# A change to a kernel

A Trainium2 kernel in raw Bass. Each change is traced through the code before it is run; then its result is given, and at the end why.

## The inputs

From the reference program:

~~~python
kernel_name = 'mk_gnn_preln_d1_gnn_r64_88fd55'
~~~

The reference program's inputs, by name, type and shape:

~~~text
x: float32 [50000, 256]
src: int32 [12500]
dst: int32 [12500]
L0_gnn_Wq: float32 [256, 256]
L0_gnn_Wk: float32 [256, 256]
L0_gnn_Wv: float32 [256, 256]
L0_gnn_Wo_w: float32 [256, 256]
L0_gnn_Wo_b: float32 [256]
L0_gnn_ln1_g: float32 [256]
L0_gnn_ln1_b: float32 [256]
L0_gnn_ln2_g: float32 [256]
L0_gnn_ln2_b: float32 [256]
L0_gnn_ffn_w1: float32 [256, 512]
L0_gnn_ffn_b1: float32 [512]
L0_gnn_ffn_w2: float32 [512, 256]
L0_gnn_ffn_b2: float32 [256]
~~~

## The kernel

This version passes the check below. Parts that the changes do not touch are left out, as marked.

~~~python
import numpy as np
import concourse.bass as bass
from concourse import mybir
from contextlib import ExitStack
N, E, D, H, F = 50000, 12500, 256, 8, 512
P = 128
KD = D // P
KF = F // P
HD = D // H
SCALE = HD ** -0.5
LN_EPS = 1e-5
SUM_EPS = 1e-8
GT = 4
GR = GT * P
EG = -(-E // GR)
# ... lines 16 to 18 left out
NG = -(-N // GR)
NFILL = 2 * EG
FR = -(-N // (P * NFILL))
NP = P * NFILL * FR
# ... lines 23 to 29 left out
class Step:
    def __init__(self, c, i=None, unroll=1):
        self.c, self.i, self.unroll = c, i, unroll
    def __add__(self, d):
        return Step(self.c + d, self.i, self.unroll)
    def exists(self, n):
        return self.i is not None or 0 <= self.c < n
    def times(self, k, extra=0):
        return k * self.c + extra if self.i is None else self.i * (k * self.unroll) + (k * self.c + extra)
    def after(self, k):
        assert self.i is None or self.c >= k
        return self.c >= k
    def use(self, ring, k=1, extra=0):
        c = self.c // ring + 1
        return k * c + extra if self.i is None else self.i * (k * (self.unroll // ring)) + (k * c + extra)
# ... lines 45 to 52 left out
def hold(engine, semaphore, value, passed):
    engine.wait_ge(semaphore, value)
    engine.sem_inc(passed, 1)
def score_stage(nc, x, ends_cols, wq, wk, wv, wo_b, vt, score_dram, agg_dram):
    with ExitStack() as ctx:
        def sb(name, shape, dt=f32):
            return ctx.enter_context(nc.sbuf_tensor(name, shape, dt))
        def sem(name):
            return ctx.enter_context(nc.semaphore(name))
        ident = sb("a_ident", [P, P])
# ... lines 63 to 69 left out
        stats = sb("a_stats", [P, 2, 2, GT, 6])
        mv = sb("a_mv", [P, 2, 2, GT, 2])
        veps = sb("a_veps", [P, 2, 2, GT])
        rstd = sb("a_rstd", [P, 2, 2, GT])
        nmean = sb("a_nmean", [P, 2, 2, GT])
        nmr = sb("a_nmr", [P, 2, 2, GT])
        mhalf = sb("a_mhalf", [P, 2, GT])
# ... lines 77 to 83 left out
        T = ctx.enter_context(nc.psum_tensor("a_T", [P, KD, GR], f32))
# ... lines 85 to 87 left out
        S = ctx.enter_context(nc.psum_tensor("a_S", [P, GR], f32))
# ... lines 89 to 92 left out
        stats_done, mv_done, veps_done, rstd_done, nmr_done = (
            sem("a_stats_done"), sem("a_mv_done"), sem("a_veps_done"), sem("a_rstd_done"), sem("a_nmr_done"))
        h_done = [sem("a_hd_done"), sem("a_hs_done")]
        t_done = [sem("a_td_done"), sem("a_ts_done")]
        hi_done = [sem("a_hid_done"), sem("a_his_done")]
        lo_done = [sem("a_lod_done"), sem("a_los_done")]
# ... lines 99 to 101 left out
        stored = [sem(f"a_stored{r}") for r in range(2)]
        passed, pool_passed = sem("a_passed"), sem("a_pool_passed")
        FIRST, LO, HI = -4, 2, 2 + (EG - 6) // 4 * 4
        with nc.Block() as block:
# ... lines 106 to 110 left out
                def step(s):
                    if s.exists(EG):
                        sp.wait_ge(s_out, s.times(1, 1))
                        sp.dma_start(score_dram[:, bass.ds(s.times(GR), GR)], score[s.c % 2][:])\
                          .then_inc(stored[s.c % 2], 16)
# ... lines 116 to 162 left out
            def _(dve):
# ... lines 164 to 170 left out
                def step(s):
                    g = s + 2
                    if g.exists(EG):
# ... lines 174 to 180 left out
                        for side in range(2):
                            hold(dve, stats_done, g.times(2 * GT, (side + 1) * GT), passed)
                            for j in range(GT):
                                ins = nc.vector.bn_aggr(mv[:, r, side, j, :], stats[:, r, side, j, :])
# ... lines 185 to 203 left out
            def _(act):
# ... lines 205 to 208 left out
                def step(s):
                    if s.exists(EG):
                        for n in range(NFILL // EG):
                            part = table[bass.ds(s.times(NFILL // EG, n), 1)].rearrange("o p r d -> (o p) r d")
# ... lines 213 to 238 left out
                    if g.exists(EG):
# ... lines 240 to 242 left out
                        for side in range(2):
# ... lines 244 to 246 left out
                            for j in range(GT):
                                ins = nc.scalar.activation(h[side][:, j, :], xg[side][g.c % 4][:, j, :], ACT.Relu,
                                                           bias=nmr[:, r, side, j:j + 1], scale=rstd[:, r, side, j:j + 1])
# ... lines 250 to 252 left out
            def _(pe):
                pe.wait_ge(consts, 6)
                pe.wait_ge(w_split, 3)
                def project(out, n, side, c):
                    for k in range(KD):
                        for p, (w, a) in enumerate(((w_hi, ht_hi), (w_hi, ht_lo), (w_lo, ht_hi))):
                            ins = nc.tensor.matmul(out, w[n][:, k, c * P:(c + 1) * P], a[side][:, k, :],
                                                   start=(k == 0 and p == 0), stop=(k == KD - 1 and p == 2))
                    return ins
                def transpose(g, side):
                    pe.wait_ge(h_done[side], g.times(1, 1))
                    if side == 1:
                        pe.wait_ge(lo_done[0], g.times(KD, KD))
                    elif g.after(1):
                        pe.wait_ge(lo_done[1], g.times(KD))
                    for j in range(GT):
                        for k in range(KD):
                            ins = nc.tensor.transpose(T[:, k, j * P:(j + 1) * P],
                                                      h[side][:, j, k * P:(k + 1) * P], ident[:])
                    ins.then_inc(t_done[side], 1)
                def step(s):
# ... lines 274 to 293 left out
                    if s.exists(EG):
# ... lines 295 to 297 left out
                        for k in range(KD):
                            ins = nc.tensor.matmul(S[0:H, :], head_of[:, k, :], prod[:, k, :],
# ... lines 300 to 302 left out
def softmax_stage(nc, dst_windows, score_dram, alpha_dram, cont_dram):
    with ExitStack() as ctx:
        def sb(name, shape, dt=f32):
            return ctx.enter_context(nc.sbuf_tensor(name, shape, dt))
        def sem(name):
            return ctx.enter_context(nc.semaphore(name))
# ... lines 309 to 312 left out
        ident = sb("b_ident", [P, P])
        one = sb("b_one", [1, 1])
        ends = sb("b_ends", [P, 2])
        rows = sb("b_rows", [1, 2, P])
# ... lines 317 to 320 left out
        loaded, consts, dve_done, rows_done, col_done, exp_done, stored = (
# ... lines 322 to 324 left out
        with nc.Block() as block:
# ... lines 326 to 333 left out
            def _(dve):
                n = [0]
                def done(ins):
                    n[0] += 1
                    ins.then_inc(dve_done, 1)
                    dve.wait_ge(dve_done, n[0])
# ... lines 340 to 344 left out
                def scan(number, out, values, op, back):
                    turn = slice(None, None, -1) if back else slice(None)
# ... lines 347 to 352 left out
                    to = carry[:, 0:P] if back else carry[:, 1:P + 1]
# ... lines 354 to 387 left out
            def _(sp):
# ... lines 389 to 391 left out
                sp.dma_start(cont_dram.rearrange("o (c e) -> (o c) e", c=SC), cont[0:SC, 0:SE]).then_inc(stored, 16)
                sp.wait_ge(dve_done, marks["alpha"])
                sp.dma_start(alpha_dram.rearrange("h (c e) -> (h c) e", c=SC), weight[:]).then_inc(stored, 16)
                sp.wait_ge(stored, 32)
def message_stage(nc, dst_cols, next_cols, wo, wo_b, vt, alpha_dram, cont_dram, agg_dram):
    with ExitStack() as ctx:
        def sb(name, shape, dt=f32):
            return ctx.enter_context(nc.sbuf_tensor(name, shape, dt))
        def sem(name):
            return ctx.enter_context(nc.semaphore(name))
# ... lines 402 to 411 left out
        rows = [sb(f"c_rows{r}", [P, GT, D]) for r in range(2)]
        A = [ctx.enter_context(nc.psum_tensor(f"c_A{r}", [P, KD, GR], f32)) for r in range(2)]
        Y = [ctx.enter_context(nc.psum_tensor(f"c_Y{r}", [P, GT, D], f32)) for r in range(2)]
        loaded, consts, same_done, index_done = sem("c_loaded"), sem("c_consts"), sem("c_same_done"), sem("c_index_done")
        group_in = [sem(f"c_group_in{r}") for r in range(2)]
        a_done, msg_done, total_done, y_done, rows_done = (
            sem("c_a_done"), sem("c_msg_done"), sem("c_total_done"), sem("c_y_done"), sem("c_rows_done"))
        scattered = [sem(f"c_scattered{r}") for r in range(2)]
        row_set, passed = sem("c_row_set"), sem("c_passed")
        FIRST, LO, HI = -1, 3, EG - 2
        with nc.Block() as block:
            @block.sync
            def _(sp):
                sp.dma_start(dst[:], dst_cols).then_inc(loaded, 16)
                sp.dma_start(nxt[:], next_cols).then_inc(loaded, 16)
                sp.dma_start(w[:], wo.rearrange("(k p) n -> p k n", p=P)).then_inc(loaded, 16)
                sp.dma_start(bias_row[:], wo_b.broadcast_to([P, D])).then_inc(loaded, 16)
                def step(s):
                    g = s + 1
                    if g.exists(EG):
                        r = g.c % 2
                        if g.after(2):
                            sp.wait_ge(total_done, g.times(KD, -KD))
                        sp.dma_start(alpha[r][:], alpha_dram[:, bass.ds(g.times(GR), GR)]).then_inc(group_in[r], 16)
                        sp.dma_start(cont[r][:], cont_dram[:, bass.ds(g.times(GR), GR)].broadcast_to([P, GR]))\
                          .then_inc(group_in[r], 16)
                pipeline(sp, FIRST, EG, LO, HI, 2, step)
            @block.tensor
            def _(pe):
                pe.wait_ge(consts, 3)
                pe.wait_ge(loaded, 64)
                def step(s):
                    g = s + 1
                    if g.exists(EG):
                        r = g.c % 2
                        pe.wait_ge(group_in[r], g.use(2, 32))
                        if g.after(2):
                            pe.wait_ge(msg_done, g.times(KD, -KD))
                        for c in range(KD):
                            nc.tensor.matmul(A[r][:, c, :], spread[:, c, :], alpha[r][:], start=True, stop=True)\
                                .then_inc(a_done, 1)
                    if s.exists(EG):
                        r = s.c % 2
                        pe.wait_ge(total_done, s.times(KD, KD))
                        if s.after(2):
                            pe.wait_ge(rows_done, s.times(1, -1))
                        for j in range(GT):
                            for k in range(KD):
                                ins = nc.tensor.matmul(Y[r][:, j, :], total[r][:, k, j * P:(j + 1) * P], w[:, k, :],
                                                       start=(k == 0), stop=(k == KD - 1))
                        ins.then_inc(y_done, 1)
                pipeline(pe, FIRST, EG, LO, HI, 2, step)
            @block.vector
            def _(dve):
# ... lines 466 to 468 left out
                nc.vector.scalar_tensor_tensor(row_of[:], same[:], float(SKIP), dst[:], ALU.mult, ALU.add)\
                    .then_inc(index_done, 1)
                def step(s):
                    if s.exists(EG):
                        r = s.c % 2
                        dve.wait_ge(group_in[r], s.use(2, 32))
                        if s.after(2):
                            dve.wait_ge(y_done, s.times(1, -1))
                        for c in range(KD):
                            dve.wait_ge(a_done, s.times(KD, c + 1))
                            nc.vector.tensor_tensor(msg[r][:, c, :], A[r][:, c, :],
                                                    vt[:, c, bass.ds(s.times(GR), GR)], ALU.mult).then_inc(msg_done, 1)
                        for c in range(KD):
                            dve.wait_ge(msg_done, s.times(KD, c + 1))
                            if s.after(1):
                                dve.wait_ge(total_done, s.times(KD, c - 1))
                            before = total[1 - r][:, c, GR - 1:GR] if s.after(1) else 0.0
                            nc.vector.tensor_tensor_scan(total[r][:, c, :], cont[r][:], msg[r][:, c, :], before,
                                                         ALU.mult, ALU.add).then_inc(total_done, 1)
                    g = s + -1
                    if g.exists(EG):
                        r = g.c % 2
                        dve.wait_ge(y_done, g.times(1, 1))
                        if g.after(2):
                            dve.wait_ge(scattered[r], (g + -2).use(2, 16 * GT))
                        nc.vector.tensor_tensor(rows[r][:], Y[r][:], bias_row[:].rearrange("p (j d) -> p j d", j=1)
                                                .broadcast_to([P, GT, D]), ALU.add).then_inc(rows_done, 1)
                pipeline(dve, 0, EG + 1, LO, HI, 2, step)
            @block.gpsimd
            def _(pool):
# ... lines 499 to 504 left out
                                        pattern=[[-P, KD], [-1, P]], channel_multiplier=HD).then_inc(consts, 1)
                pool.wait_ge(index_done, 1)
                def step(s):
                    if s.exists(EG):
                        r = s.c % 2
                        pool.wait_ge(rows_done, s.times(1, 1))
                        nc.gpsimd.tensor_copy(row_now[r][:], row_of[:, bass.ds(s.times(GT), GT)]).then_inc(row_set, 1)
                        hold(pool, row_set, s.times(1, 1), passed)
                        for j in range(GT):
                            nc.gpsimd.indirect_dma_start(
                                agg_dram, bass.IndirectOffsetOnAxis(row_now[r][:, j:j + 1], 0),
                                rows[r][:, j, :], None, bounds_check=N - 1, oob_is_err=False,
                            ).then_inc(scattered[r], 16)
                pipeline(pool, 0, EG, LO, HI, 2, step)
                for r in range(2):
                    pool.wait_ge(scattered[r], 16 * GT * ((EG + 1 - r) // 2))
def node_stage(nc, x, given, w1, w2, out, agg_dram):
    with ExitStack() as ctx:
        def sb(name, shape, dt=f32):
            return ctx.enter_context(nc.sbuf_tensor(name, shape, dt))
        def sem(name):
# ... lines 526 to 576 stand in the diff
            def _(sp):
                sp.dma_start(w1_raw[:], w1.rearrange("(k p) n -> p k n", p=P)).then_inc(w_in, 16)
# ... lines 579 to 598 stand in the diff
            def _(pool):
                nc.gpsimd.memset(ident[:], 0.0).then_inc(consts, 1)
                nc.gpsimd.memset(mhalf[:], -0.5).then_inc(consts, 1)
                pool.wait_ge(consts, 2)
# ... lines 603 to 640 stand in the diff
                def done(ins):
                    n[0] += 1
                    ins.then_inc(prep, 1)
                    dve.wait_ge(prep, n[0])
                dve.wait_ge(w_in, N_IN)
                dve.wait_ge(bias_ps, 1)
                done(nc.vector.tensor_tensor(fb1_col[:], fb1_col[:], FF[:, 0, 0:KF], ALU.add))
                for k in range(KD):
                    done(nc.vector.tensor_scalar(w1_raw[:, k, :], w1_raw[:, k, :], g1_col[:, k:k + 1], None, ALU.mult))
                done(nc.vector.tensor_copy(w1_hi[:], w1_raw[:]))
# ... lines 651 to 772 stand in the diff
                for c in range(KF):
                    for k in range(KD):
                        ins = nc.tensor.matmul(FF[:, 0, c:c + 1], w1_raw[:, k, c * P:(c + 1) * P], b1_col[:, k:k + 1],
                                               start=(k == 0), stop=(k == KD - 1))
# ... lines 777 to 827 stand in the diff
        cont_dram = nc.dram_tensor("cont_scratch", [1, EP], f32).ap()
        agg_dram = nc.dram_tensor("agg_scratch", [NP, D], f32).ap()
        with nc.sbuf_tensor("vt", [P, KD, EP], f32) as vt:
# ... lines 831 to 837 stand in the diff
    import concourse.bacc as _bacc
    from concourse import mybir as _mybir
    from concourse.bass_utils import run_bass_kernel_spmd as _run
    given = {k: _np.asarray(v) for k, v in inputs.items()}
    src, dst = given["src"], given["dst"]
    def columns(a, fill):
        padded = _np.full(EP, fill, a.dtype)
        padded[:E] = a
        return padded.reshape(EG, GT, P).transpose(2, 0, 1)
    ext = _np.full(EP + 2, N, dst.dtype)
    ext[0], ext[-1] = -1, N + 1
    ext[1:E + 1] = dst
    windows = _np.stack([ext[c * SE:c * SE + SE + 2] for c in range(SC)])
    L = "L0_gnn_"
    arrays = dict(
        x=given["x"], ends_cols=_np.stack([columns(dst, 0), columns(src, 0)], axis=2).reshape(P, -1),
        dst_row_cols=_np.ascontiguousarray(ext[1:-1].reshape(EG * GT, P).T),
        next_cols=_np.ascontiguousarray(ext[2:].reshape(EG * GT, P).T),
# ... lines 856 to 866 stand in the diff
        a = _np.ascontiguousarray(a)
        host[f"in_{name}"] = a
        args[name] = nc.dram_tensor(f"in_{name}", a.shape, _mybir.dt.from_np(a.dtype), kind="ExternalInput").ap()
    args["out"] = nc.dram_tensor("out_0", (N, D), _mybir.dt.float32, kind="ExternalOutput").ap()
    program(nc, **args)
    r = _run(nc, [host], core_ids=[0])
    return r.results[0]["out_0"]
~~~

## The check

Each version is built for the chip and then run in the instruction-level simulator with its race detector on. The run must end, and the outputs must be finite and agree with the reference within bounds. A version can fail by a data race, a semaphore race, a deadlock, NaN or inf, wrong values, a read of memory that it has not written, or a refusal by the build. The simulator fills memory that was never written with NaN and refuses most reads of bytes that still belong to an earlier tile.

## Change 1, to the kernel above

~~~diff
--- before.py
+++ after.py
@@ -526,51 +526,59 @@
             return ctx.enter_context(nc.semaphore(name))
         def psum(name, shape):
             return ctx.enter_context(nc.psum_tensor(name, shape, f32))
-        XR, ZR, NR = 8, 4, 4
+        XR, ZR, NR, FB = 8, 4, 4, 3
         w1_raw, w2_raw = sb("d_w1_raw", [P, KD, F]), sb("d_w2_raw", [P, KF, D])
         w1_hi, w1_lo = sb("d_w1_hi", [P, KD, F], f32r), sb("d_w1_lo", [P, KD, F], f32r)
         w2_hi, w2_lo = sb("d_w2_hi", [P, KF, D], f32r), sb("d_w2_lo", [P, KF, D], f32r)
         g1_col, b1_col, fb1_col = sb("d_g1_col", [P, KD]), sb("d_b1_col", [P, KD]), sb("d_fb1_col", [P, KF])
         g2_row, b2_wide = sb("d_g2_row", [P, D]), sb("d_b2_wide", [P, GT, D])
-        res_col = sb("d_res_col", [P, KD])
+        g1_row, res_row, fb2_row = sb("d_g1_row", [P, D]), sb("d_res_row", [P, D]), sb("d_fb2_row", [P, D])
         ident = sb("d_ident", [P, P])
-        mhalf = sb("d_mhalf", [P, GT])
+        mhalf = sb("d_mhalf", [P, 2, GT])
         xt = [sb(f"d_x{r}", [P, GT, D]) for r in range(XR)]
         z = [sb(f"d_z{r}", [P, GT, D]) for r in range(ZR)]
         zn = [sb(f"d_zn{r}", [P, GT, D]) for r in range(2)]
+        u = [sb(f"d_u{r}", [P, GT, D]) for r in range(2)]
         zt_hi, zt_lo = sb("d_zt_hi", [P, KD, GR], f32r), sb("d_zt_lo", [P, KD, GR], f32r)
         act_hi, act_lo = sb("d_act_hi", [P, KF, GR], f32r), sb("d_act_lo", [P, KF, GR], f32r)
-        ut = sb("d_ut", [P, KD, GR])
         o = [sb(f"d_o{r}", [P, GT, D]) for r in range(2)]
-        norm = {n: dict(stats=sb(f"d_stats_{n}", [P, NR, GT, 6]), mv=sb(f"d_mv_{n}", [P, NR, GT, 2]),
-                        veps=sb(f"d_veps_{n}", [P, NR, GT]), rstd=sb(f"d_rstd_{n}", [P, NR, GT]),
-                        nmean=sb(f"d_nmean_{n}", [P, NR, GT]), nmr=sb(f"d_nmr_{n}", [P, NR, GT]), stats_done=sem(f"d_stats_done_{n}"),
-                        mv_done=sem(f"d_mv_done_{n}"), veps_done=sem(f"d_veps_done_{n}"),
-                        rstd_done=sem(f"d_rstd_done_{n}"), nmr_done=sem(f"d_nmr_done_{n}")) for n in "xzy"}
-        FF = psum("d_F", [P, KF, GR])
-        T = FF[:, 0:KD, :]
+        zx_stats, zx_mv = sb("d_zx_stats", [P, NR, 2, GT, 6]), sb("d_zx_mv", [P, NR, 2, GT, 2])
+        zx_nmean, zx_veps = sb("d_zx_nmean", [P, NR, 2, GT]), sb("d_zx_veps", [P, NR, 2, GT])
+        zx_rstd, zx_nmr = sb("d_zx_rstd", [P, NR, 2, GT]), sb("d_zx_nmr", [P, NR, 2, GT])
+        y_stats, y_mv = sb("d_y_stats", [P, 2, GT, 6]), sb("d_y_mv", [P, 2, GT, 2])
+        y_veps, y_rstd = sb("d_y_veps", [P, 2, GT]), sb("d_y_rstd", [P, 2, GT])
+        T, FF = psum("d_T", [P, GR]), psum("d_F", [P, FB, GR])
         Y = [psum(f"d_Y{r}", [P, GT, D]) for r in range(2)]
         w_in, consts, prep, bias_ps = sem("d_w_in"), sem("d_consts"), sem("d_prep"), sem("d_bias_ps")
+        y_open = sem("d_y_open")
         x_in = [sem(f"d_x_in{r}") for r in range(XR)]
         b2_in = [sem(f"d_b2_in{r}") for r in range(XR)]
         agg_in = [sem(f"d_agg_in{r}") for r in range(ZR)]
         stored = [sem(f"d_stored{r}") for r in range(2)]
+        zstats_done, xstats_done, ystats_done = sem("d_zstats_done"), sem("d_xstats_done"), sem("d_ystats_done")
+        zmv_done, xmv_done, ymv_done = sem("d_zmv_done"), sem("d_xmv_done"), sem("d_ymv_done")
+        zx_veps_done, zx_rstd_done, zx_nmr_done = sem("d_zx_veps_done"), sem("d_zx_rstd_done"), sem("d_zx_nmr_done")
+        y_veps_done, y_rstd_done = sem("d_y_veps_done"), sem("d_y_rstd_done")
         h_done, zn_done = sem("d_h_done"), sem("d_zn_done")
+        scaled, u_done, seeded = sem("d_scaled"), sem("d_u_done"), sem("d_seeded")
         t_done, hi_done, lo_done = sem("d_t_done"), sem("d_hi_done"), sem("d_lo_done")
         f_done, gelu_done, ghi_done, glo_done = sem("d_f_done"), sem("d_gelu_done"), sem("d_ghi_done"), sem("d_glo_done")
-        ut_done = sem("d_ut_done")
         ffn_done, centred, o_done = sem("d_ffn_done"), sem("d_centred"), sem("d_o_done")
-        passed, pool_passed = sem("d_passed"), sem("d_pool_passed")
         v = given
         vectors = ((g1_col, v["g1_col"]), (b1_col, v["b1_col"]), (fb1_col, v["fb1_col"]),
                    (g2_row, v["g2"].broadcast_to([P, D])),
                    (b2_wide, v["b2"].rearrange("o (j d) -> o j d", j=1).broadcast_to([P, GT, D])),
-                   (res_col, v["fb2_col"]))
+                   (g1_row, v["g1"].broadcast_to([P, D])), (res_row, v["b1"].broadcast_to([P, D])),
+                   (fb2_row, v["fb2"].broadcast_to([P, D])))
         N_IN = 16 * (2 + len(vectors))
         FIRST, LAST = -6, NG + 1
         PREP = 8
+        def there(g):
+            return 0 <= g < NG
+        def wide(row):
+            return row[:].rearrange("p (j d) -> p j d", j=1).broadcast_to([P, GT, D])
         def rows_of(table, g):
-            at = g.times(GR) if g.i is not None or g.c < NG - 1 else N - GR
+            at = g * GR if g < NG - 1 else N - GR
             return table[bass.ds(at, GR), :].rearrange("(p j) d -> p j d", j=GT)
         with nc.Block() as block:
             @block.sync
@@ -579,20 +587,18 @@
                 sp.dma_start(w2_raw[:], w2.rearrange("(k p) n -> p k n", p=P)).then_inc(w_in, 16)
                 for to, of in vectors:
                     sp.dma_start(to[:], of).then_inc(w_in, 16)
-                def step(s):
+                for s in range(FIRST, LAST):
                     g = s + 6
-                    if g.exists(NG):
-                        if g.after(XR):
-                            sp.wait_ge(o_done, g.times(1, 1 - XR))
-                        sp.dma_start(xt[g.c % XR][:], rows_of(x, g)).then_inc(x_in[g.c % XR], 16)
-                    g = s + -1
-                    if g.exists(NG):
-                        sp.wait_ge(o_done, g.times(1, 1))
-                        if g.i is None and g.c == NG - 1:
-                            sp.wait_ge(stored[(g.c - 1) % 2], (g + -1).use(2, 16))
-                        sp.dma_start(rows_of(out, g), o[g.c % 2][:]).then_inc(stored[g.c % 2], 16)
-                for s in range(FIRST, LAST):
-                    step(Step(s))
+                    if there(g):
+                        if g >= XR:
+                            sp.wait_ge(o_done, g + 1 - XR)
+                        sp.dma_start(xt[g % XR][:], rows_of(x, g)).then_inc(x_in[g % XR], 16)
+                    g = s - 1
+                    if there(g):
+                        sp.wait_ge(o_done, g + 1)
+                        if g == NG - 1:
+                            sp.wait_ge(stored[(g - 1) % 2], 16 * ((g - 1) // 2 + 1))
+                        sp.dma_start(rows_of(out, g), o[g % 2][:]).then_inc(stored[g % 2], 16)
                 for r in range(2):
                     sp.wait_ge(stored[r], 16 * ((NG + 1 - r) // 2))
             @block.gpsimd
@@ -603,38 +609,46 @@
                 nc.gpsimd.affine_select(out=ident[:], in_=ident[:], compare_op=ALU.not_equal, fill=1.0, base=0,
                                         pattern=[[-1, P]], channel_multiplier=1).then_inc(consts, 1)
                 pool.wait_ge(w_in, N_IN)
-                def scales(n, g):
-                    q, r = norm[n], g.c % NR
-                    hold(pool, q["mv_done"], g.times(1, 1), pool_passed)
-                    if n != "y":
-                        nc.gpsimd.tensor_scalar(q["nmean"][:, r], q["mv"][:, r, :, 0], -1.0, 0.0, ALU.mult, ALU.add)
-                    nc.gpsimd.tensor_scalar(q["veps"][:, r], q["mv"][:, r, :, 1], 1.0, LN_EPS, ALU.mult, ALU.add)\
-                        .then_inc(q["veps_done"], 1)
-                    pool.wait_ge(q["veps_done"], g.times(1, 1))
-                    nc.gpsimd.tensor_tensor(q["rstd"][:, r], q["veps"][:, r], mhalf[:], ALU.pow)\
-                        .then_inc(q["rstd_done"], 1)
-                    if n != "y":
-                        pool.wait_ge(q["rstd_done"], g.times(1, 1))
-                        nc.gpsimd.tensor_tensor(q["nmr"][:, r], q["nmean"][:, r], q["rstd"][:, r], ALU.mult)\
-                            .then_inc(q["nmr_done"], 1)
-                def step(s):
+                pool.wait_ge(prep, PREP)
+                turns = 0
+                for s in range(FIRST, LAST):
+                    y, yr = s - 1, (s - 1) % 2
+                    if there(y):
+                        pool.wait_ge(ymv_done, y + 1)
+                        nc.gpsimd.tensor_scalar(y_veps[:, yr], y_mv[:, yr, :, 1], 1.0, LN_EPS, ALU.mult, ALU.add)\
+                            .then_inc(y_veps_done, 1)
+                        pool.wait_ge(y_veps_done, y + 1)
+                        nc.gpsimd.tensor_tensor(y_rstd[:, yr], y_veps[:, yr], mhalf[:, 0], ALU.pow).then_inc(y_rstd_done, 1)
                     g = s + 3
-                    if g.exists(NG):
-                        pool.wait_ge(h_done, g.times(1, 1))
-                        pool.dma_start(z[g.c % ZR][:], rows_of(agg_dram, g), accum_op=ALU.add)\
-                            .then_inc(agg_in[g.c % ZR], 16)
-                        pool.dma_start(xt[g.c % XR][:], b2_wide[:], accum_op=ALU.add).then_inc(b2_in[g.c % XR], 16)
-                    g = s + 4
-                    if g.exists(NG):
-                        scales("x", g)
-                    g = s + -1
-                    if g.exists(NG):
-                        scales("y", g)
-                    g = s + 2
-                    if g.exists(NG):
-                        scales("z", g)
-                for s in range(FIRST, LAST):
-                    step(Step(s))
+                    if there(g):
+                        pool.wait_ge(h_done, g + 1)
+                        pool.dma_start(z[g % ZR][:], rows_of(agg_dram, g), accum_op=ALU.add).then_inc(agg_in[g % ZR], 16)
+                        pool.dma_start(xt[g % XR][:], b2_wide[:], accum_op=ALU.add).then_inc(b2_in[g % XR], 16)
+                    g = s + 1
+                    if there(g):
+                        pool.wait_ge(zn_done, g + 1)
+                        if g >= 2:
+                            pool.wait_ge(seeded, g - 1)
+                        nc.gpsimd.tensor_tensor(u[g % 2][:], zn[g % 2][:], wide(g1_row), ALU.mult).then_inc(scaled, 1)
+                        pool.wait_ge(scaled, g + 1)
+                        nc.gpsimd.tensor_tensor(u[g % 2][:], u[g % 2][:], wide(res_row), ALU.add).then_inc(u_done, 1)
+                    gz, gx = s + 2, s + 5
+                    if there(gz) or there(gx):
+                        r, part = (s - FIRST) % NR, slice(0 if there(gz) else 1, 2 if there(gx) else 1)
+                        if there(gz):
+                            pool.wait_ge(zmv_done, gz + 1)
+                        if there(gx):
+                            pool.wait_ge(xmv_done, gx + 1)
+                        turns += 1
+                        nc.gpsimd.tensor_scalar(zx_nmean[:, r, part], zx_mv[:, r, part, :, 0], -1.0, 0.0, ALU.mult, ALU.add)
+                        nc.gpsimd.tensor_scalar(zx_veps[:, r, part], zx_mv[:, r, part, :, 1], 1.0, LN_EPS, ALU.mult, ALU.add)\
+                            .then_inc(zx_veps_done, 1)
+                        pool.wait_ge(zx_veps_done, turns)
+                        nc.gpsimd.tensor_tensor(zx_rstd[:, r, part], zx_veps[:, r, part], mhalf[:, part], ALU.pow)\
+                            .then_inc(zx_rstd_done, 1)
+                        pool.wait_ge(zx_rstd_done, turns)
+                        nc.gpsimd.tensor_tensor(zx_nmr[:, r, part], zx_nmean[:, r, part], zx_rstd[:, r, part], ALU.mult)\
+                            .then_inc(zx_nmr_done, 1)
             @block.vector
             def _(dve):
                 n = [0]
@@ -651,122 +665,136 @@
                 done(nc.vector.tensor_tensor(w1_lo[:], w1_raw[:], w1_hi[:].bitcast(f32), ALU.subtract))
                 done(nc.vector.tensor_copy(w2_hi[:], w2_raw[:]))
                 done(nc.vector.tensor_tensor(w2_lo[:], w2_raw[:], w2_hi[:].bitcast(f32), ALU.subtract))
-                done(nc.vector.tensor_tensor(res_col[:], res_col[:], b1_col[:], ALU.add))
-                def statistics(name, g, t):
-                    q, r = norm[name], g.c % NR
-                    for j in range(GT):
-                        nc.vector.bn_stats(q["stats"][:, r, j, :], t[:, j, :]).then_inc(q["stats_done"], 1)
-                    hold(dve, q["stats_done"], g.times(GT, GT), passed)
-                    for j in range(GT):
-                        ins = nc.vector.bn_aggr(q["mv"][:, r, j, :], q["stats"][:, r, j, :])
-                    ins.then_inc(q["mv_done"], 1)
+                done(nc.vector.tensor_tensor(res_row[:], res_row[:], fb2_row[:], ALU.add))
                 def low_part(s, c):
-                    dve.wait_ge(ghi_done, s.times(KF, c + 1))
-                    nc.vector.tensor_tensor(act_lo[:, c, :], FF[:, c, :], act_hi[:, c, :].bitcast(f32),
-                                            ALU.subtract).then_inc(glo_done, 1)
-                def step(s):
-                    y = s + -1
-                    q, yr, yn = norm["y"], y.c % 2, y.c % NR
-                    if y.exists(NG):
-                        dve.wait_ge(ffn_done, y.times(1, 1))
-                        statistics("y", y, Y[yr])
-                        dve.wait_ge(q["mv_done"], y.times(1, 1))
+                    if there(s):
+                        dve.wait_ge(ghi_done, KF * s + c + 1)
+                        nc.vector.tensor_tensor(act_lo[:, c, :], FF[:, (KF * s + c) % FB, :], act_hi[:, c, :].bitcast(f32),
+                                                ALU.subtract).then_inc(glo_done, 1)
+                def z_low_part(g, k):
+                    if there(g):
+                        dve.wait_ge(hi_done, KD * g + k + 1)
+                        nc.vector.tensor_tensor(zt_lo[:, k, :], T[:], zt_hi[:, k, :].bitcast(f32), ALU.subtract)\
+                            .then_inc(lo_done, 1)
+                for s in range(FIRST, LAST):
+                    y, yr, r = s - 1, (s - 1) % 2, (s - FIRST) % NR
+                    gz, gx = s + 2, s + 5
+                    def output(rows):
+                        if there(y):
+                            if 0 in rows:
+                                dve.wait_ge(y_rstd_done, y + 1)
+                                dve.wait_ge(b2_in[y % XR], 16 * (y // XR + 1))
+                                if y >= 2:
+                                    dve.wait_ge(stored[yr], 16 * (y // 2))
+                            for j in rows:
+                                dve.wait_ge(centred, GT * y + j + 1)
+                                ins = nc.vector.scalar_tensor_tensor(o[yr][:, j, :], Y[yr][:, j, :], y_rstd[:, yr, j:j + 1],
+                                                                     xt[y % XR][:, j, :], ALU.mult, ALU.add)
+                            if GT - 1 in rows:
+                                ins.then_inc(o_done, 1)
+                    if there(y):
+                        dve.wait_ge(ffn_done, y + 1)
                         for j in range(GT):
-                            nc.vector.scalar_tensor_tensor(Y[yr][:, j, :], Y[yr][:, j, :], q["mv"][:, yn, j, 0:1],
+                            nc.vector.bn_stats(y_stats[:, yr, j, :], Y[yr][:, j, :]).then_inc(ystats_done, 1)
+                        for j in range(GT):
+                            dve.wait_ge(ystats_done, GT * y + j + 1)
+                            ins = nc.vector.bn_aggr(y_mv[:, yr, j, :], y_stats[:, yr, j, :])
+                        ins.then_inc(ymv_done, 1)
+                        dve.wait_ge(ymv_done, y + 1)
+                        for j in range(GT):
+                            nc.vector.scalar_tensor_tensor(Y[yr][:, j, :], Y[yr][:, j, :], y_mv[:, yr, j, 0:1],
                                                            g2_row[:], ALU.subtract, ALU.mult).then_inc(centred, 1)
-                    if s.exists(NG):
-                        low_part(s, 0)
-                    g = s + 2
-                    if g.exists(NG):
-                        dve.wait_ge(agg_in[g.c % ZR], g.use(ZR, 16))
-                        statistics("z", g, z[g.c % ZR])
-                    if s.exists(NG):
-                        low_part(s, 1)
-                        low_part(s, 2)
-                    if y.exists(NG):
-                        dve.wait_ge(q["rstd_done"], y.times(1, 1))
-                        dve.wait_ge(b2_in[y.c % XR], y.use(XR, 16))
-                        dve.wait_ge(centred, y.times(GT, GT))
-                        if y.after(2):
-                            dve.wait_ge(stored[yr], (y + -2).use(2, 16))
+                    low_part(s, 0)
+                    if there(gz):
+                        dve.wait_ge(agg_in[gz % ZR], 16 * (gz // ZR + 1))
                         for j in range(GT):
-                            ins = nc.vector.scalar_tensor_tensor(o[yr][:, j, :], Y[yr][:, j, :], q["rstd"][:, yn, j:j + 1],
-                                                                 xt[y.c % XR][:, j, :], ALU.mult, ALU.add)
-                        ins.then_inc(o_done, 1)
-                    if s.exists(NG):
-                        low_part(s, 3)
-                    g = s + 1
-                    if g.exists(NG):
-                        dve.wait_ge(hi_done, g.times(1, 1))
-                        nc.vector.tensor_tensor(zt_lo[:], T, zt_hi[:].bitcast(f32), ALU.subtract).then_inc(lo_done, 1)
-                    g = s + 5
-                    if g.exists(NG):
-                        dve.wait_ge(x_in[g.c % XR], g.use(XR, 16))
-                        statistics("x", g, xt[g.c % XR])
-                for s in range(FIRST, LAST):
-                    step(Step(s))
+                            nc.vector.bn_stats(zx_stats[:, r, 0, j, :], z[gz % ZR][:, j, :]).then_inc(zstats_done, 1)
+                    if there(gx):
+                        dve.wait_ge(x_in[gx % XR], 16 * (gx // XR + 1))
+                        for j in range(GT // 2):
+                            nc.vector.bn_stats(zx_stats[:, r, 1, j, :], xt[gx % XR][:, j, :]).then_inc(xstats_done, 1)
+                    low_part(s, 1)
+                    if there(gz):
+                        for j in range(GT):
+                            dve.wait_ge(zstats_done, GT * gz + j + 1)
+                            ins = nc.vector.bn_aggr(zx_mv[:, r, 0, j, :], zx_stats[:, r, 0, j, :])
+                        ins.then_inc(zmv_done, 1)
+                    if there(gx):
+                        for j in range(GT // 2, GT):
+                            nc.vector.bn_stats(zx_stats[:, r, 1, j, :], xt[gx % XR][:, j, :]).then_inc(xstats_done, 1)
+                    low_part(s, 2)
+                    if there(gx):
+                        for j in range(GT):
+                            dve.wait_ge(xstats_done, GT * gx + j + 1)
+                            ins = nc.vector.bn_aggr(zx_mv[:, r, 1, j, :], zx_stats[:, r, 1, j, :])
+                        ins.then_inc(xmv_done, 1)
+                    z_low_part(s + 1, 0)
+                    low_part(s, 3)
+                    output((0, 1))
+                    z_low_part(s + 1, 1)
+                    output((2, 3))
             @block.scalar
             def _(act):
                 act.wait_ge(prep, PREP)
-                def normalize(name, g, to, of, j, func=ACT.Identity):
-                    q, r = norm[name], g.c % NR
-                    return nc.scalar.activation(to[:, j, :], of[:, j, :], func, bias=q["nmr"][:, r, j:j + 1],
-                                                scale=q["rstd"][:, r, j:j + 1])
-                def step(s):
-                    def norm_z(tiles):
-                        g = s + 1
-                        if g.exists(NG):
-                            if 0 in tiles:
-                                act.wait_ge(norm["z"]["nmr_done"], g.times(1, 1))
-                                if g.after(2):
-                                    act.wait_ge(t_done, g.times(1, -1))
-                            for j in tiles:
-                                ins = normalize("z", g, zn[g.c % 2], z[g.c % ZR], j)
-                            if GT - 1 in tiles:
+                act.wait_ge(y_open, 1)
+                for s in range(FIRST, LAST):
+                    gz, gx = s + 1, s + 4
+                    def norm_z(rows):
+                        if there(gz):
+                            at = gz - 2 - FIRST
+                            if 0 in rows:
+                                act.wait_ge(zx_nmr_done, at + 1)
+                                if gz >= 2:
+                                    act.wait_ge(t_done, KD * (gz - 1))
+                                    act.wait_ge(scaled, gz - 1)
+                            for j in rows:
+                                ins = nc.scalar.activation(zn[gz % 2][:, j, :], z[gz % ZR][:, j, :], ACT.Identity,
+                                                           bias=zx_nmr[:, at % NR, 0, j:j + 1], scale=zx_rstd[:, at % NR, 0, j:j + 1])
+                            if GT - 1 in rows:
                                 ins.then_inc(zn_done, 1)
-                    def norm_x(tiles):
-                        g = s + 4
-                        if g.exists(NG):
-                            if 0 in tiles:
-                                act.wait_ge(norm["x"]["nmr_done"], g.times(1, 1))
-                            for j in tiles:
-                                ins = normalize("x", g, z[g.c % ZR], xt[g.c % XR], j, ACT.Relu)
-                            if GT - 1 in tiles:
+                    def norm_x(rows):
+                        if there(gx):
+                            at = gx - 5 - FIRST
+                            if 0 in rows:
+                                act.wait_ge(zx_nmr_done, at + 1)
+                            for j in rows:
+                                ins = nc.scalar.activation(z[gx % ZR][:, j, :], xt[gx % XR][:, j, :], ACT.Relu,
+                                                           bias=zx_nmr[:, at % NR, 1, j:j + 1], scale=zx_rstd[:, at % NR, 1, j:j + 1])
+                            if GT - 1 in rows:
                                 ins.then_inc(h_done, 1)
                     def gelu(c):
-                        if s.exists(NG):
-                            act.wait_ge(f_done, s.times(KF, c + 1))
-                            nc.scalar.activation(FF[:, c, :], FF[:, c, :], ACT.Gelu, bias=fb1_col[:, c:c + 1])\
-                                .then_inc(gelu_done, 1)
+                        if there(s):
+                            act.wait_ge(f_done, KF * s + c + 1)
+                            bank = FF[:, (KF * s + c) % FB, :]
+                            nc.scalar.activation(bank, bank, ACT.Gelu, bias=fb1_col[:, c:c + 1]).then_inc(gelu_done, 1)
                     def high_part(c):
-                        if s.exists(NG):
-                            act.wait_ge(gelu_done, s.times(KF, c + 1))
-                            nc.scalar.activation(act_hi[:, c, :], FF[:, c, :], ACT.Identity).then_inc(ghi_done, 1)
+                        if there(s):
+                            act.wait_ge(gelu_done, KF * s + c + 1)
+                            nc.scalar.activation(act_hi[:, c, :], FF[:, (KF * s + c) % FB, :], ACT.Identity).then_inc(ghi_done, 1)
+                    def z_high_part(k):
+                        if there(s + 1):
+                            act.wait_ge(t_done, KD * (s + 1) + k + 1)
+                            nc.scalar.activation(zt_hi[:, k, :], T[:], ACT.Identity).then_inc(hi_done, 1)
                     norm_z((0, 1))
                     gelu(0)
                     norm_z((2,))
                     high_part(0)
                     gelu(1)
                     norm_z((3,))
+                    if there(s):
+                        act.wait_ge(u_done, s + 1)
+                        if s >= 2:
+                            act.wait_ge(o_done, s - 1)
+                        nc.scalar.activation(Y[s % 2][:], u[s % 2][:], ACT.Identity).then_inc(seeded, 1)
                     high_part(1)
                     gelu(2)
-                    norm_x((0,))
                     high_part(2)
                     gelu(3)
-                    norm_x((1,))
+                    z_high_part(0)
                     high_part(3)
-                    g = s + 1
-                    if g.exists(NG):
-                        act.wait_ge(t_done, g.times(1, 1))
-                        nc.scalar.activation(zt_hi[:], T, ACT.Identity).then_inc(hi_done, 1)
-                    norm_x((2, 3))
-                    if g.exists(NG):
-                        act.wait_ge(lo_done, g.times(1, 1))
-                        for k in range(KD):
-                            nc.scalar.activation(ut[:, k, :], T[:, k, :], ACT.Identity, bias=res_col[:, k:k + 1],
-                                                 scale=g1_col[:, k:k + 1]).then_inc(ut_done, 1)
-                for s in range(FIRST, LAST):
-                    step(Step(s))
+                    norm_x((0, 1, 2))
+                    z_high_part(1)
+                    norm_x((3,))
             @block.tensor
             def _(pe):
                 pe.wait_ge(w_in, N_IN)
@@ -777,51 +805,49 @@
                 ins.then_inc(bias_ps, 1)
                 pe.wait_ge(consts, 3)
                 pe.wait_ge(prep, PREP)
-                def step(s):
-                    out = Y[s.c % 2]
-                    if s.exists(NG):
-                        pe.wait_ge(lo_done, s.times(1, 1))
+                for r in range(2):
+                    for j in range(0, GT, 2):
+                        ins = nc.tensor.matmul(Y[r][:, j:j + 2, :], ident[:], w2_raw[:, j:j + 2, :], start=True, stop=True)
+                ins.then_inc(y_open, 1)
+                def transposes(g, k):
+                    if there(g):
+                        if k == 0:
+                            pe.wait_ge(zn_done, g + 1)
+                        if KD * g + k >= 1:
+                            pe.wait_ge(lo_done, KD * g + k)
+                        for j in range(GT):
+                            ins = nc.tensor.transpose(T[:, j * P:(j + 1) * P], zn[g % 2][:, j, k * P:(k + 1) * P], ident[:])
+                        ins.then_inc(t_done, 1)
+                for s in range(FIRST, LAST):
+                    if there(s):
                         for c in range(KF):
-                            if c < KD:
-                                pe.wait_ge(ut_done, s.times(KD, c + 1))
-                            elif s.after(1):
-                                pe.wait_ge(glo_done, s.times(KF, c + 1 - KF))
+                            turn = KF * s + c
+                            if c == 0:
+                                pe.wait_ge(lo_done, KD * (s + 1))
+                            if turn >= FB:
+                                pe.wait_ge(glo_done, turn + 1 - FB)
                             for k in range(KD):
                                 for p, (w, a) in enumerate(((w1_hi, zt_hi), (w1_hi, zt_lo), (w1_lo, zt_hi))):
-                                    ins = nc.tensor.matmul(FF[:, c, :], w[:, k, c * P:(c + 1) * P], a[:, k, :],
+                                    ins = nc.tensor.matmul(FF[:, turn % FB, :], w[:, k, c * P:(c + 1) * P], a[:, k, :],
                                                            start=(k == 0 and p == 0), stop=(k == KD - 1 and p == 2))
                             ins.then_inc(f_done, 1)
-                        if s.after(2):
-                            pe.wait_ge(o_done, s.times(1, -1))
-                        pe.wait_ge(ut_done, s.times(KD, KD))
-                        for j in range(GT):
-                            for k in range(KD):
-                                nc.tensor.matmul(out[:, j, k * P:(k + 1) * P], ut[:, k, j * P:(j + 1) * P], ident[:],
-                                                 is_transpose=True, start=(j % 2 == 0 and k == 0), stop=False,
-                                                 skip_group_check=True)
-                    g = s + 1
-                    if g.exists(NG):
-                        pe.wait_ge(zn_done, g.times(1, 1))
-                        if g.after(1):
-                            pe.wait_ge(glo_done, g.times(KF, KD - KF))
-                        for j in range(GT):
-                            for k in range(KD):
-                                ins = nc.tensor.transpose(T[:, k, j * P:(j + 1) * P],
-                                                          zn[g.c % 2][:, j, k * P:(k + 1) * P], ident[:])
-                        ins.then_inc(t_done, 1)
-                    if s.exists(NG):
-                        for c in range(KF):
-                            pe.wait_ge(glo_done, s.times(KF, c + 1))
+                    transposes(s + 1, 0)
+                    if there(s):
+                        pe.wait_ge(seeded, s + 1)
+                    for c in range(KF):
+                        if there(s):
+                            pe.wait_ge(glo_done, KF * s + c + 1)
                             for j in range(GT):
                                 for a, w in ((act_hi, w2_hi), (act_lo, w2_hi), (act_hi, w2_lo)):
-                                    ins = nc.tensor.matmul(out[:, j, :], a[:, c, j * P:(j + 1) * P], w[:, c, :],
+                                    ins = nc.tensor.matmul(Y[s % 2][:, j, :], a[:, c, j * P:(j + 1) * P], w[:, c, :],
                                                            start=False, stop=(c == KF - 1 and w is w2_lo),
                                                            skip_group_check=True)
+                        if c == 1:
+                            transposes(s + 1, 1)
+                    if there(s):
                         ins.then_inc(ffn_done, 1)
-                for s in range(FIRST, LAST):
-                    step(Step(s))
-def program(nc, x, ends_cols, dst_row_cols, next_cols, dst_windows, wq, wk, wv, wo, wo_b, g2, b2,
-            g1_col, b1_col, fb1_col, fb2_col, w1, w2, out):
+def program(nc, x, ends_cols, dst_row_cols, next_cols, dst_windows, wq, wk, wv, wo, wo_b, g1, b1, fb2, g2, b2,
+            g1_col, b1_col, fb1_col, w1, w2, out):
     with ExitStack() as ctx:
         score_dram = nc.dram_tensor("score_scratch", [H, EP], f32).ap()
         alpha_dram = nc.dram_tensor("alpha_scratch", [H, EP], f32).ap()
@@ -831,7 +857,7 @@
             score_stage(nc, x, ends_cols, wq, wk, wv, wo_b, vt, score_dram, agg_dram)
             softmax_stage(nc, dst_windows, score_dram, alpha_dram, cont_dram)
             message_stage(nc, dst_row_cols, next_cols, wo, wo_b, vt, alpha_dram, cont_dram, agg_dram)
-        vectors = dict(g2=g2, b2=b2, g1_col=g1_col, b1_col=b1_col, fb1_col=fb1_col, fb2_col=fb2_col)
+        vectors = dict(g1=g1, b1=b1, fb2=fb2, g2=g2, b2=b2, g1_col=g1_col, b1_col=b1_col, fb1_col=fb1_col)
         node_stage(nc, x, vectors, w1, w2, out, agg_dram)
 def kernel(**inputs):
     import numpy as _np
@@ -856,11 +882,12 @@
         dst_windows=_np.ascontiguousarray(_np.concatenate([windows] * H)),
         wq=given[L + "Wq"], wk=given[L + "Wk"], wv=given[L + "Wv"], wo=given[L + "Wo_w"],
         wo_b=given[L + "Wo_b"].reshape(1, D),
+        g1=given[L + "ln1_g"].reshape(1, D), b1=given[L + "ln1_b"].reshape(1, D), fb2=given[L + "ffn_b2"].reshape(1, D),
         g2=given[L + "ln2_g"].reshape(1, D), b2=given[L + "ln2_b"].reshape(1, D),
         g1_col=_np.ascontiguousarray(given[L + "ln1_g"].reshape(KD, P).T),
         b1_col=_np.ascontiguousarray(given[L + "ln1_b"].reshape(KD, P).T),
         fb1_col=_np.ascontiguousarray(given[L + "ffn_b1"].reshape(KF, P).T),
-        fb2_col=_np.ascontiguousarray(given[L + "ffn_b2"].reshape(KD, P).T), w1=given[L + "ffn_w1"], w2=given[L + "ffn_w2"])
+        w1=given[L + "ffn_w1"], w2=given[L + "ffn_w2"])
     nc = _bacc.Bacc("TRN2", target_bir_lowering=False, num_devices=1)
     args, host = {}, {}
     for name, a in arrays.items():
~~~

### Trace

1. The hunks, in order.
   - Buffers: `res_col`, `ut` and the `norm` dictionary go. `g1_row`, `res_row`, `fb2_row`, `u[2]`, `zx_*` (NR=4 slots × 2 parts) and `y_*` (2 slots) come. `mhalf` becomes [P,2,GT].
   - PSUM: `T` becomes its own [P,GR], `FF` becomes [P,3,GR], `Y` is unchanged.
   - Semaphores: `y_open`, `scaled`, `u_done`, `seeded` and the z/x/y statistics and `zx_*_done` are new. `ut_done`, `passed` and `pool_passed` go.
   - Sync: `Step` is replaced by plain integers.
   - Pool: y scales, accumulate DMAs, `u`, then one joint z/x scale block counted by `turns`.
   - Vector: per-bank low parts, split statistics, output in two halves.
   - Scalar: waits by `at`, seeding of `Y`, per-k `zt_hi`.
   - Tensor: opening matmuls on `Y`, ring of three `FF` banks, transposes per k.
   - `program` and host: `g1`, `b1`, `fb2` rows added, `fb2_col` removed.

2. Space. PSUM: `T` is 512 fp32 = 2 KiB, one bank; `FF` three banks; each `Y` is 4 × 256 × 4 = 4 KiB, two banks. 1 + 3 + 4 = 8, exactly full. SBUF: weights 24 KiB, `xt` 32, `z` 16, `zn` 8, `u` 8, `zt` 8, `act` 16, `o` 8, rows and `b2_wide` 8, small ones about 3: near 131 KiB, far below the limit.

3. Preparation count. `done` runs once for `fb1_col`, twice for `w1_raw`, then `w1_hi`, `w1_lo`, `w2_hi`, `w2_lo`, `res_row`: 8, equal to `PREP = 8`. `res_row` is loaded with b1 and gains `fb2_row`; both are in `vectors`, and `dve.wait_ge(w_in, N_IN)` covers them with N_IN recomputed from the length. Pool reads `res_row` after `pool.wait_ge(prep, PREP)`. Closed.

4. Does seeding `Y` from ScalarE accumulate, or get overwritten? The Trainium skill's PSUM page says ScalarE writes leave the written bits alone, and a matmul without the first flag adds where the bit is set. `nc.tensor.matmul(Y[r][:, j:j + 2, :], ident[:], w2_raw[:, j:j + 2, :], start=True, stop=True)` writes 512 columns on 128 partitions, for j=0 and 2 and both r, so all four banks have every bit set. Later matmuls on `Y` use `start=False`; the `start=True` ones go to `FF` and the transposes to `T`, in other banks. ScalarE waits `y_open`. The seed adds correctly.

5. Do engines meet in a `Y` bank? For tile s, the seed waits `o_done >= s-1` (output of s-2), PE waits `seeded >= s+1`, DVE waits `ffn_done >= s+1`. With s=2: the seed needs o_done 1, which is tile 0 in the same buffer. Ordered. `u[g % 2]` is rewritten only after `seeded >= g-1`, the seed of tile g-2. Ordered too.

6. `FF` ring: turn 3 takes bank 0 and waits `glo_done >= 1`, the low part of turn 0. That low part waited on `ghi_done`, which waited on gelu. A middle trip, s=10 c=2: turn 42, bank 0, waits 40, which is turn 39 finished, also bank 0. `T`: transpose g,k waits `lo_done >= 2g+k`, the preceding use. Both close.

7. Now the joint scale count. Pool runs `for s in range(FIRST, LAST)` with FIRST = -6, and `turns += 1` sits under `if there(gz) or there(gx)`, where `gz, gx = s + 2, s + 5`.
   - s=-6: gz=-4, gx=-1. `there(-1)` is false. No turn.
   - s=-5: gx=0. turns = 1, r = 1.
   - s=-4: gx=1. turns = 2, r = 2.
   - s=-3: gx=2. turns = 3, r = 3.
   - s=-2: gz=0, gx=3. turns = 4, r = 0.
   - s=-1: gz=1, gx=4. turns = 5, r = 1.
   So after the block of step s, `zx_nmr_done` stands at s - FIRST, not s - FIRST + 1.

8. ScalarE waits `act.wait_ge(zx_nmr_done, at + 1)`. For x, `at = gx - 5 - FIRST`; gx=0 gives at=1, a wait for 2, while its scales were published by count 1. The slot `at % NR` = 1 matches r of s=-5, so the data index is right and only the count is one too high. Is the surplus harmless? It asks for the Pool block of the step after the one that made the data, so the order of Pool's work decides.

9. First trips for x. ScalarE step -4 (gx=0) needs 2. Pool step -4 reaches its block with no earlier wait, since y=-5, g=-1 and g=-3 are absent; it needs `xmv_done >= 2`, which DVE gives at its step -4. Count 2, `h_done` 1. Step -3: Pool waits `h_done >= 1` for tile 0, met, then turn 3; ScalarE gx=1 needs 3, met, `h_done` 2. Step -2: Pool waits `h_done >= 2`, met, starts the DMA for tile 1, then takes turn 4; its `zmv_done >= 1` comes from DVE step -2 after `agg_in[0]`. ScalarE gx=2 has at=3 and needs 4, met; `h_done` 3. Up to here everything advances.

10. Step -1. ScalarE begins with `norm_z((0, 1))`, gz=0: `at = gz - 2 - FIRST` = 4, so it waits `zx_nmr_done >= 5`. Pool has published 4. Pool at step -1: y=-2 absent; g=2 waits `h_done >= 3`, met; then g = s + 1 = 0 is there, and it executes `pool.wait_ge(zn_done, g + 1)`, that is `zn_done >= 1`. Only after that and the two `u` instructions does the text reach the scale block that would be turn 5.

11. Can anything else supply either value? `zn_done` is incremented only by `ins.then_inc(zn_done, 1)` under `if GT - 1 in rows` in `norm_z`, which stands behind ScalarE's wait for 5. `zx_nmr_done` is incremented only in Pool's scale block, behind Pool's wait for `zn_done` 1. Each engine's wait blocks its own later instructions. ScalarE needs Pool's fifth turn, and Pool needs ScalarE's first `zn`. The cycle is closed whatever the timing.

12. The rest stops behind it: PE step -1 waits `zn_done >= 1` in `transposes(0, 0)`, DVE waits `hi_done >= 1` in `z_low_part(0, 0)`, sync eventually waits on `o_done`. No tile of the output is stored.

13. Does a fault come earlier? The b2 accumulate into `xt` for tile 0 is issued after `h_done >= 1`, which follows both the statistics and the ScalarE read. The accumulate into `z` also follows `h_done`. Operands of the Pool instructions are all SBUF with matching shapes: `mhalf[:, part]` against `zx_veps[:, r, part]`, and `mhalf[:, 0]` against `y_veps[:, yr]`. Host names match `program`'s arguments. Nothing earlier is found.

14. Weighing. The seeding and the bank rings close. The off-by-one between `turns` and `at + 1` is certain on every schedule and meets Pool's `zn_done` wait at step -1, before any output. The forecast is a hang in the node stage.

Verdict before the run: it deadlocks (chance of passing: 2 in 100).

### Result

The version deadlocked.

~~~text
DeadlockException: Deadlock detected!
simulate(): machine quiescent with 66 timeline(s) still parked — deadlock:
  core 0 I-12385: parked on SemWait { wait: SyncWait { sync_type: semaphore, id: 198, ant_name: Some("d_zx_nmr_done"), wait_mode: sem_ge_imm, wait_value: Some(5), wait_reg: None }, receive_overhead_ns: 8 }
  core 0 I-15811: parked on SemWait { wait: SyncWait { sync_type: semaphore, id: 202, ant_name: Some("d_zn_done"), wait_mode: sem_ge_imm, wait_value: Some(1), wait_reg: None }, receive_overhead_ns: 29 }
[cut]
~~~

## Trying a fix

Steps 7 to 11 found this. I-12385 is ScalarE waiting `d_zx_nmr_done` 5 for gz=0; I-15811 is PE waiting `d_zn_done` 1 in `transposes(0, 0)`, the same value that Pool waits for; the rest is cut. Step -6 has no turn, so both `at + 1` waits must ask for `at`, the turn that made the data.

~~~diff
--- before.py
+++ after.py
@@ -744,5 +744,5 @@
                             at = gz - 2 - FIRST
                             if 0 in rows:
-                                act.wait_ge(zx_nmr_done, at + 1)
+                                act.wait_ge(zx_nmr_done, at)
                                 if gz >= 2:
                                     act.wait_ge(t_done, KD * (gz - 1))
@@ -757,5 +757,5 @@
                             at = gx - 5 - FIRST
                             if 0 in rows:
-                                act.wait_ge(zx_nmr_done, at + 1)
+                                act.wait_ge(zx_nmr_done, at)
                             for j in rows:
                                 ins = nc.scalar.activation(z[gx % ZR][:, j, :], xt[gx % XR][:, j, :], ACT.Relu,
~~~

Turns are unbroken from step -5 to NG-3, so Pool step q ends with count q - FIRST, exactly `at` for both users. The wait for gz=0 becomes 4, met before Pool needs `zn_done`. Slots stay as they were. Later trips recount without a cycle, since each engine asks for work of the same or an earlier step. The risk is a race over the reused statistics slots or the seeded banks that the hang hid. Chance of passing: 83 in 100.

The patched version passed the check.

The run confirms that both waits for `at` let the program end with right values in the simulator; the patched version was not run on a chip. It cures the fault and gives up no part of the change. The two hunks ran together, so the `norm_x` one is not proven alone. The races that the forecast feared over reused statistics slots and seeded banks did not show. That each engine asks for work of the same or an earlier step does not by itself exclude a cycle: the wait for 5 asked for Pool's turn of the same step and hung. No further place with this slip is printed.

## Why change 1 failed

A wait on a shared counter must ask for at least the number of increments made up to and including the producer's own. A higher number also waits for later increments, and that hangs where one of them needs work that the waiting engine does only after the wait. Here the first step makes no increment, so the producer's step counted from `FIRST`, plus one, is one too high. Before the change each norm had its own `nmr_done`, counted by tile with `g.times(1, 1)`, so an empty first step could not shift it. The rule is in the code: two in-order engines each wait for the other's later increment. A chip would hang as well.

The trace in hindsight. The forecast was right, with the real cause. Steps 7, 10 and 11 decided it: the turn count, the wait for 5 against 4, and the closed cycle. The result leaves step 8's question about the x wait to counting. By count that wait alone would only delay: ScalarE gives `zn_done` in `norm_z` before it reaches `norm_x`, so Pool can go on to the next turn, and for the last x tile, gx = NG - 1, Pool's z-only steps still supply it. The patched version settles the seeding and ring doubts of steps 4 to 6 for the simulator only.

To carry over. When a counter is advanced only in steps where a condition holds, and waits on it are computed from the step number, count the first steps by hand and check the first wait that sits in a loop with another engine.
